# A change to a kernel

A Trainium2 kernel in Tile for eight cores. Each change is traced through the code before it is run; then its result is given, and at the end why.

## The inputs

From the reference program:

~~~python
kernel_name = 'mk_sandwich_d1_jaxref_r4_061a62'
~~~

The reference program's inputs, by name, type and shape, before any split over the cores:

~~~text
L0_attn_hidden_states: bfloat16 [2, 1024, 512]
L0_attn_w_qkv: bfloat16 [512, 1536]
L0_attn_b_qkv: bfloat16 [1536]
L0_attn_w_proj: bfloat16 [512, 512]
L0_attn_b_proj: bfloat16 [512]
L0_ffn_gate_w: bfloat16 [8, 512]
L0_ffn_w1: bfloat16 [8, 352, 512]
L0_ffn_w2: bfloat16 [8, 512, 352]
L0_ffn_w3: bfloat16 [8, 352, 512]
L0_ffn_sw1: bfloat16 [352, 512]
L0_ffn_sw2: bfloat16 [512, 352]
L0_ffn_sw3: bfloat16 [352, 512]
L0_ffn_expert_bias: bfloat16 [8]
~~~

## The kernel

This version passes the check below.

~~~python
import numpy as np
import concourse.bass as bass
from concourse import mybir
BF = mybir.dt.bfloat16
F32 = mybir.dt.float32
ACTF = mybir.ActivationFunctionType
ALU = mybir.AluOpType
G8 = [list(range(8))]
NH = 16
def input_shard_spec():
    s8 = ("core_a", "core_b", "hbm")
    return {
        "L0_ffn_w1": (s8, None, None),
        "L0_ffn_w2": (s8, None, None),
        "L0_ffn_w3": (s8, None, None),
        "L0_ffn_sw1": (s8, None),
        "L0_ffn_sw2": (s8, None),
        "L0_ffn_sw3": (s8, None),
    }
def _bf_pieces(v):
    import ml_dtypes
    v = v.astype(np.float32)
    out = []
    for _ in range(3):
        p = v.astype(ml_dtypes.bfloat16)
        out.append(p)
        v = v - p.astype(np.float32)
    return out
def _alibi_tables():
    import ml_dtypes
    S = 1024
    ka = np.zeros((4, 128, S), ml_dtypes.bfloat16)
    qa = np.zeros((4, 128, S), ml_dtypes.bfloat16)
    start = 2.0 ** (-0.5)
    for g in range(4):
        for i in range(4):
            slope = np.float64(np.float32(start * start ** (4 * g + i)))
            v = np.float32(32.0 * slope * np.arange(S))
            vq = np.float32(32.0 * slope * (np.arange(S) + 64))
            for j, (p, pq) in enumerate(zip(_bf_pieces(v), _bf_pieces(vq))):
                r0 = (32, 0, 96, 64)[i] + j
                ka[g, r0] = p
                qa[g, r0] = 1.0
                ka[g, r0 + 3] = 1.0
                qa[g, r0 + 3] = -pq
    return ka, qa
def kernel(tc, ins, outs):
    import ml_dtypes
    nc = tc.nc
    x = ins["L0_attn_hidden_states"]
    out = outs[0]
    ka_np, qa_np = _alibi_tables()
    kqa_d = nc.inline_tensor(np.ascontiguousarray(np.stack([ka_np, qa_np], axis=2)), name="alibi_kq")
    mk = np.zeros((128, 132), np.float32)
    mk[:, 0:128] = np.eye(128)
    mk[:, 128] = (np.arange(128) // 32) % 2 == 0
    mk[:, 129] = 1 - mk[:, 128]
    mk[:, 130] = mk[:, 129]
    mk[:, 131] = mk[:, 128]
    cst_d = nc.inline_tensor(mk.astype(ml_dtypes.bfloat16), name="consts")
    from contextlib import ExitStack
    with ExitStack() as st:
        cp = st.enter_context(tc.sbuf_pool(name="const", bufs=1))
        pp = st.enter_context(tc.psum_pool(name="ps", bufs=2))
        fst = ExitStack()
        fp = fst.enter_context(tc.sbuf_pool(name="front", bufs=1))
        wp = fst.enter_context(tc.sbuf_pool(name="work", bufs=2))
        pid = nc.partition_id()
        b = pid // 4
        g = pid % 4
        xt = fp.tile([128, 8, 512], BF, name="xt")
        xf = x[:, :, :].rearrange("b s d -> (b s) d")
        def load_x(t0, n):
            nc.sync.dma_start(out=xt[:, t0:t0 + n, :],
                              in_=xf[bass.ds(b * 1024 + 128 * t0, 128 * n), :].rearrange("(t p) d -> p t d", p=128))
        w1n = fp.tile([128, 3, 512], BF, name="w1n")
        w3n = fp.tile([128, 3, 512], BF, name="w3n")
        def load_w(wn, nm, eng):
            eng.dma_start(out=wn[:, 0:2, :], in_=ins[nm][0, 0:256, :].rearrange("(r p) d -> p r d", p=128))
            eng.dma_start(out=wn[0:96, 2, :], in_=ins[nm][0, 256:352, :])
        cst = cp.tile([128, 132], BF, name="cst")
        nc.scalar.dma_start(out=cst[:], in_=cst_d[:, :])
        ident = cst[:, 0:128]
        load_w(w1n, "L0_ffn_w1", nc.scalar)
        warm = cp.tile([128, 8], F32, name="warm")
        load_x(0, 2)
        load_x(2, 2)
        bqk = cp.tile([128, 2, 1], BF, name="bqk")
        bv = ins["L0_attn_b_qkv"][:].rearrange("(j c o) -> j c o", j=3, o=1)
        for j in range(2):
            nc.gpsimd.dma_start(out=bqk[:, j, :], in_=bv[j, bass.ds(g * 128, 128), :])
        bvb = fp.tile([128, 128], BF, name="bvb")
        nc.gpsimd.dma_start(out=bvb[:], in_=bv[2, bass.ds(g * 128, 128), :].rearrange("c o -> o c").to_broadcast([128, 128]))
        wq = fp.tile([128, 4, 3, 128], BF, name="wq")
        wqv = ins["L0_attn_w_qkv"][:, :].rearrange("(k p) (j c) -> p k j c", p=128, j=3)
        for j in range(3):
            nc.sync.dma_start(out=wq[:, :, j, :], in_=wqv[:, :, j, bass.ds(g * 128, 128)])
        kqaug = fp.tile([128, 2, 1024], BF, name="kqaug")
        nc.sync.dma_start(out=kqaug[:], in_=kqa_d[:, :, :, :].rearrange("g p j s -> (g p) j s")[bass.ds(g * 128, 128), :, :])
        load_x(4, 2)
        load_x(6, 2)
        load_w(w3n, "L0_ffn_w3", nc.sync)
        s13n = fp.tile([44, 2, 512], BF, name="s13n")
        nc.sync.dma_start(out=s13n[:, 0, :], in_=ins["L0_ffn_sw1"][:, :])
        nc.sync.dma_start(out=s13n[:, 1, :], in_=ins["L0_ffn_sw3"][:, :])
        w2n = fp.tile([128, 4, 352], BF, name="w2n")
        nc.sync.dma_start(out=w2n[:], in_=ins["L0_ffn_w2"][0, :, :].rearrange("(r p) h -> p r h", p=128))
        s2n = fp.tile([64, 352], BF, name="s2n")
        nc.sync.dma_start(out=s2n[:], in_=ins["L0_ffn_sw2"][:, :])
        gn = cp.tile([8, 512], BF, name="gn")
        nc.sync.dma_start(out=gn[:], in_=ins["L0_ffn_gate_w"][:, :])
        wpj = cp.tile([128, 4, 512], BF, name="wpj")
        nc.sync.dma_start(out=wpj[:], in_=ins["L0_attn_w_proj"][:, :].rearrange("(k p) c -> p k c", p=128))
        bpj = cp.tile([128, 512], BF, name="bpj")
        ebias = cp.tile([128, 8], BF, name="ebias")
        nc.sync.dma_start(out=ebias[:], in_=ins["L0_ffn_expert_bias"][:].rearrange("(o c) -> o c", o=1).to_broadcast([128, 8]))
        xo = cp.tile([128, 2, 512], BF, name="xo")
        nc.sync.dma_start(out=xo[:], in_=x[:, bass.ds(pid * 128, 128), :].rearrange("b p d -> p b d"))
        mhalf = cp.tile([128, 8], F32, name="mhalf")
        nc.gpsimd.memset(mhalf[:], -0.5)
        nc.gpsimd.memset(bpj[:], 0.0)
        nc.sync.dma_start(out=bpj[0:1, :], in_=ins["L0_attn_b_proj"][:].rearrange("(o c) -> o c", o=1))
        V1 = fp.tile([128, 8, 4, 33], BF, name="V1")
        my2 = cp.tile([128, 3, 576], BF, name="my2")
        nc.gpsimd.memset(my2[:, 2, :], 0.0)
        row0 = cp.tile([128, 128], BF, name="row0")
        nc.gpsimd.memset(row0[:], 0.0)
        nc.gpsimd.memset(row0[0:1, :], 1.0)
        msk = fp.tile([128, 4], F32, name="msk")
        zz = fp.tile([128, 512], BF, name="zz")
        nc.vector.memset(zz[:], 0.0)
        nc.vector.memset(warm[:], 0.0)
        nc.vector.memset(V1[:, :, :, 32:33], 1.0)
        nc.scalar.activation(warm[:, 0:1], warm[:, 1:2], ACTF.Exp)
        nc.gpsimd.tensor_copy(msk[:], cst[:, 128:132])
        def stats(src, mv):
            s6 = wp.tile([128, 6], F32, name="bn6", tag="bn6", bufs=3)
            nc.vector.bn_stats(s6[:], src)
            nc.vector.bn_aggr(mv, s6[:])
        def rstd(out_, var, n):
            ve = wp.tile([128, 2], F32, name="ve", bufs=4)
            nc.vector.tensor_scalar(ve[:, 0:n], var, 1e-5, None, ALU.add)
            nc.gpsimd.tensor_tensor(out_, ve[:, 0:n], mhalf[:, 0:n], ALU.pow)
        xT = fp.tile([128, 4, 1024], BF, name="xT")
        qkT = fp.tile([128, 2, 2, 1024], BF, name="qkT")
        bxy = cp.tile([128, 2, 2], F32, name="bxy")
        aug = fp.tile([128, 2, 2, 1024], BF, name="aug")
        mvs = [fp.tile([128, 2, 2], F32, name=f"mv1_{c}") for c in range(4)]
        rs = [fp.tile([128, 2], F32, name=f"r1_{c}") for c in range(4)]
        xns = [fp.tile([128, 2, 512], BF, name=f"xn{c}") for c in range(4)]
        pqs = [None] * 4
        def f_stats(c):
            for i in range(2):
                stats(xt[:, 2 * c + i, :], mvs[c][:, i, :])
            rstd(rs[c][:], mvs[c][:, :, 1:2].rearrange("p a o -> p (a o)"), 2)
        def f_norm(c):
            for i in range(2):
                nc.vector.tensor_scalar(xns[c][:, i, :], xt[:, 2 * c + i, :], mvs[c][:, i, 0:1], rs[c][:, i:i + 1], ALU.subtract, ALU.mult)
        def f_tr(c):
            tg = dict(tag="big", bufs=3) if c < 2 else dict(tag="ms", bufs=1)
            pt = pp.tile([128, 2, 4, 128], BF, name="ptx", **tg)
            for i in range(2):
                for k in range(4):
                    nc.tensor.transpose(pt[:, i, k, :], xns[c][:, i, 128 * k:128 * k + 128], ident)
            dst = xT[:, :, 256 * c:256 * c + 256].rearrange("p k (i q) -> p i k q", i=2)
            if c == 1:
                nc.scalar.copy(dst, pt[:])
            else:
                nc.vector.tensor_copy(dst, pt[:])
        def f_proj(c, parts=(0, 1, 2)):
            cs = slice(256 * c, 256 * c + 256)
            if parts[0] == 0:
                pqs[c] = pp.tile([128, 4, 256], F32, name="pq", tag="big", bufs=3)
            pq = pqs[c]
            for j in parts:
                if j < 2:
                    for k in range(4):
                        nc.tensor.matmul(pq[:, j, :], wq[:, k, j, :], xT[:, k, cs], start=(k == 0), stop=(k == 3))
                else:
                    for i in range(2):
                        t = 2 * c + i
                        for k in range(4):
                            nc.tensor.matmul(pq[:, 2, 128 * i:128 * i + 128], xT[:, k, 128 * t:128 * t + 128], wq[:, k, 2, :],
                                             start=(k == 0), stop=(k == 3))
        def f_bias():
            for j in range(2):
                nc.gpsimd.tensor_scalar(bxy[:, j, :], msk[:, 0:2], bqk[:, j, :], None, ALU.mult)
        def f_aug(c0, c1):
            gs = slice(256 * c0, 256 * c1)
            for w in range(2):
                nc.scalar.activation(aug[:, 0, w, gs], kqaug[:, 1, gs], ACTF.Identity, scale=msk[:, 2 + w:3 + w], bias=bxy[:, 0, w:w + 1])
                nc.gpsimd.tensor_scalar(aug[:, 1, w, gs], kqaug[:, 0, gs], msk[:, 2 + w:3 + w], bxy[:, 1, w:w + 1], ALU.mult, ALU.add)
        def f_evac(c):
            cs = slice(256 * c, 256 * c + 256)
            pq = pqs[c]
            for w in range(2):
                for j in range(2):
                    nc.vector.scalar_tensor_tensor(qkT[:, j, w, cs], pq[:, j, :], msk[:, w:w + 1], aug[:, j, w, cs], ALU.mult, ALU.add)
            nc.vector.tensor_tensor(V1[:, 2 * c:2 * c + 2, :, 0:32],
                                    pq[:, 2, :].rearrange("p (t h d) -> p t h d", t=2, h=4),
                                    bvb[:].rearrange("p (o h d) -> p o h d", o=1, h=4).to_broadcast([128, 2, 4, 32]), ALU.add)
        attnT = cp.tile([128, 8, 128], BF, name="attnT")
        steps = [(c, kb) for c in range(4) for kb in range(2 * c + 2)]
        PTs, pvts, pvbs = {}, {}, {}
        def filler(n):
            c, kb = steps[n]
            if kb > 0:
                nc.tensor.matmul(pvbs[c][:, 264:456], zz[:, 0:128], zz[:, 0:192], start=False, stop=True, skip_group_check=True)
        def a_qk(n):
            c, kb = steps[n]
            off = max(0, kb - 2 * c) * 128
            PT = wp.tile([128, 4, 256], BF, name="PT", bufs=4)
            PTs[n] = PT
            sc = pp.tile([128, 4, 256], F32, name="sc", tag="big", bufs=3)
            ks = slice(128 * kb, 128 * kb + 128)
            qs = slice(256 * c + off, 256 * c + 256)
            for w in range(2):
                for rg in range(2):
                    hs = slice(64 * rg, 64 * rg + 64)
                    nc.tensor.matmul(sc[:, 2 * rg + w, off:], qkT[hs, 1, w, ks], qkT[hs, 0, w, qs], start=True, stop=True,
                                     tile_position=(64 * rg, 0), skip_group_check=True)
            nc.scalar.activation(PT[:, :, off:], sc[:, :, off:], ACTF.Exp, scale=1.0 / 32)
            if kb >= 2 * c:
                nc.gpsimd.affine_select(PT[:, :, off:off + 128], PT[:, :, off:off + 128], pattern=[[0, 4], [1, 128]],
                                        compare_op=ALU.is_ge, fill=0.0, base=0, channel_multiplier=-1)
        def a_pv(n):
            c, kb = steps[n]
            off = max(0, kb - 2 * c) * 128
            PT = PTs.pop(n)
            if kb == 0:
                pvbs[c] = pp.tile([128, 512], F32, name="pvt", tag="pv", bufs=1)
                pvts[c] = pvbs[c][:, 0:264].rearrange("p (j h d) -> p j h d", j=2, h=4)
            pvt = pvts[c]
            for j in range(off // 128, 2):
                for h in range(4):
                    nc.tensor.matmul(pvt[:, j, h, :], PT[:, h, 128 * j:128 * j + 128], V1[:, kb, h, :],
                                     start=(kb == 0 and j == 0 and h == 0), stop=(kb == 2 * c + j), skip_group_check=True)
        ans = {}
        def a_norm(c):
            pvt = pvts[c]
            rc = wp.tile([128, 2, 4, 1], F32, name="rc")
            nc.vector.reciprocal(rc[:], pvt[:, :, :, 32:33])
            an = wp.tile([128, 2, 4, 32], BF, name="an")
            ans[c] = an
            nc.vector.tensor_tensor(an[:], pvt[:, :, :, 0:32], rc[:].to_broadcast([128, 2, 4, 32]), ALU.mult)
        def a_out(c):
            pt = pp.tile([128, 2, 128], BF, name="pta", tag="ms", bufs=1)
            for j in range(2):
                nc.tensor.transpose(pt[:, j, :], ans[c][:, j, :, :].rearrange("p h d -> p (h d)"), ident)
            nc.vector.tensor_copy(attnT[:, 2 * c:2 * c + 2, :], pt[:])
        my13 = cp.tile([128, 4, 792], BF, name="my13")
        def weights13(a):
            wn = (w1n, w3n)[a]
            pt = pp.tile([128, 2, 4, 128], BF, name="ptw", tag="big", bufs=3)
            for r in range(2):
                for k in range(4):
                    nc.tensor.transpose(pt[:, r, k, :], wn[:, r, 128 * k:128 * k + 128], ident)
            nc.scalar.copy(my13[:, :, 352 * a:352 * a + 256].rearrange("p k (r c) -> p r k c", r=2), pt[:])
        def weights13b():
            pt = pp.tile([128, 2, 4, 128], BF, name="ptw2", tag="big", bufs=3)
            for a, wn in enumerate((w1n, w3n)):
                for k in range(4):
                    nc.tensor.transpose(pt[:, a, k, 0:96], wn[0:96, 2, 128 * k:128 * k + 128], ident[0:96, 0:96])
            nc.scalar.copy(my13[:, :, 0:704].rearrange("p k (a c) -> p a k c", a=2)[:, :, :, 256:352], pt[:, :, :, 0:96])
            pt = pp.tile([128, 2, 4, 44], BF, name="ptw3", tag="ms", bufs=1)
            for a in range(2):
                for k in range(4):
                    nc.tensor.transpose(pt[:, a, k, :], s13n[:, a, 128 * k:128 * k + 128], ident[0:44, 0:44])
            nc.scalar.copy(my13[:, :, 704:792].rearrange("p k (a c) -> p a k c", a=2), pt[:])
        def weights2(d):
            pt = pp.tile([128, 3, 128], BF, name="pt2", tag="ms", bufs=1)
            w = 128 if d < 4 else 64
            for h in range(3):
                n = 128 if h < 2 else 96
                src = w2n[:, d, 128 * h:128 * h + n] if d < 4 else s2n[:, 128 * h:128 * h + n]
                nc.tensor.transpose(pt[0:n, h, 0:w], src, ident[0:w, 0:w])
            nc.vector.tensor_copy(my2[:, 0:2, 128 * d:128 * d + w], pt[:, 0:2, 0:w])
            nc.vector.tensor_copy(my2[0:96, 2, 128 * d:128 * d + w], pt[0:96, 2, 0:w])
        all13 = [cp.tile([128, 8, 2 * 792], BF, name=f"all13_{i}") for i in range(2)]
        all2 = cp.tile([128, 8, 3 * 576], BF, name="all2")
        def gather(dst, src, stream):
            with tc.collective(replica_groups=G8, shared_outs=[dst], sems=1, stream=stream) as cc:
                (recv,) = cc.sems
                inc = cc.remote_dma_broadcast_einops(dst, src, remote_sem=recv, repeat="R p f -> S p R f")
                cc.wait_inc(recv, inc, acquire=[dst])
        W13 = [a[:].rearrange("p e (k c) -> p e k c", k=2) for a in all13]
        W2 = all2[:].rearrange("p e (k c) -> p e k c", k=3)
        gT = cp.tile([128, 4, 8], BF, name="gT")
        ET = mybir.EngineType
        with tc.manual_schedule(engines={ET.PE, ET.DVE, ET.Activation, ET.Pool}):
            def warmup(n, w=512):
                pw = pp.tile([128, 512], F32, name="pw", tag="ms", bufs=1)
                for _ in range(n):
                    nc.tensor.matmul(pw[:, 0:w], zz[:, 0:128], zz[:, 0:w], start=True, stop=True, skip_group_check=True)
            warmup(8)
            weights13(0)
            f_stats(0)
            f_stats(1)
            warmup(9)
            f_norm(0)
            f_tr(0)
            f_bias()
            f_norm(1)
            warmup(1)
            f_proj(0)
            f_aug(0, 1)
            f_tr(1)
            f_aug(1, 2)
            f_stats(2)
            f_evac(0)
            f_stats(3)
            f_proj(1)
            a_qk(0)
            a_qk(1)
            f_evac(1)
            with tc.collective(replica_groups=G8, shared_outs=[all13[0][:], all13[1][:]], sems=2) as cc:
                weights13(1)
                weights13b()
                f_norm(2)
                a_qk(2)
                a_qk(3)
                f_tr(2)
                f_norm(3)
                f_aug(2, 4)
                a_pv(0)
                a_pv(1)
                for i, (dst, src) in enumerate(((all13[0], my13[:, 0:2, :]), (all13[1], my13[:, 2:4, :]))):
                    inc = cc.remote_dma_broadcast_einops(dst[:], src.rearrange("p a c -> p (a c)"), remote_sem=cc.sems[i], repeat="R p f -> S p R f")
                    cc.wait_inc(cc.sems[i], inc, acquire=[dst[:]])
                a_norm(0)
                f_proj(2)
                f_tr(3)
                f_evac(2)
                for n in range(4, 20):
                    a_qk(n)
                    if n == 5:
                        f_proj(3)
                        f_evac(3)
                    if n >= 5:
                        filler(n - 3)
                        a_pv(n - 3)
                    if n == 7:
                        a_out(0)
                    if n - 3 in (5, 11):
                        a_norm(1 if n - 3 == 5 else 2)
                    if n - 4 in (5, 11):
                        a_out(1 if n - 4 == 5 else 2)
                    if 11 <= n < 16:
                        weights2(n - 11)
            a_pv(17)
            a_pv(18)
            a_pv(19)
            a_norm(3)
            a_out(3)
            recvT = cp.tile([128, 8, 128], BF, name="recvT")
            with tc.collective(replica_groups=G8, shared_outs=[recvT[:]], sems=1, stream="attn") as cc:
                (recv,) = cc.sems
                inc = cc.remote_dma_broadcast_einops(recvT[:], attnT[:], remote_sem=recv, rearrange="R p (S s) c -> S p (R s) c", sizes={"s": 1})
                cc.wait_inc(recv, inc, acquire=[recvT[:]])
            gather(all2[:], my2[:].rearrange("p a c -> p (a c)"), "w2")
        fst.close()
        cp = st.enter_context(tc.sbuf_pool(name="back", bufs=1))
        wp = st.enter_context(tc.sbuf_pool(name="work2", bufs=2))
        pt = pp.tile([128, 4, 8], BF, name="ptg", tag="ms", bufs=1)
        for k in range(4):
            nc.tensor.transpose(pt[:, k, :], gn[:, 128 * k:128 * k + 128], ident[0:8, 0:8])
        nc.vector.tensor_copy(gT[:], pt[:])
        def ln_stats(src):
            mv = wp.tile([128, 2], F32, name="mvx", bufs=4)
            stats(src, mv[:])
            r = wp.tile([128, 1], F32, name="rx", bufs=4)
            rstd(r[:], mv[:, 1:2], 1)
            return mv, r
        x2 = cp.tile([128, 2, 512], BF, name="x2")
        fin = cp.tile([128, 2, 8, 512], BF, name="fin")
        for t in range(2):
            py = pp.tile([128, 512], F32, name="py", tag="ms", bufs=1)
            nc.tensor.matmul(py[:], row0[:], bpj[:], start=True, stop=False)
            for k in range(4):
                nc.tensor.matmul(py[:], recvT[:, 4 * t + k, :], wpj[:, k, :], start=False, stop=(k == 3))
            mv, r = ln_stats(py[:])
            x1 = wp.tile([128, 512], F32, name="x1")
            nc.vector.tensor_scalar(x1[:], py[:], mv[:, 0:1], r[:], ALU.subtract, ALU.mult)
            nc.vector.tensor_tensor(x1[:], x1[:], xo[:, t, :], ALU.add)
            mv, r = ln_stats(x1[:])
            hf = wp.tile([128, 512], F32, name="hf")
            nc.vector.tensor_scalar(hf[:], x1[:], mv[:, 0:1], r[:], ALU.subtract, ALU.mult)
            hh = wp.tile([128, 2, 512], BF, name="hh")
            nc.vector.tensor_copy(hh[:, 0, :], hf[:])
            nc.vector.tensor_tensor(hh[:, 1, :], hf[:], hh[:, 0, :], ALU.subtract)
            hT = wp.tile([128, 8, 128], BF, name="hT")
            pt = pp.tile([128, 8, 128], BF, name="pth", tag="ms", bufs=1)
            for k in range(8):
                nc.tensor.transpose(pt[:, k, :], hh[:, k // 4, 128 * (k % 4):128 * (k % 4) + 128], ident)
            nc.vector.tensor_copy(hT[:], pt[:])
            pl = pp.tile([128, 8], F32, name="pl", tag="ms", bufs=1)
            for k in range(8):
                nc.tensor.matmul(pl[:], hT[:, k, :], gT[:, k % 4, :], start=(k == 0), stop=(k == 7))
            sg = wp.tile([128, 8], F32, name="sg")
            nc.scalar.activation(sg[:], pl[:], ACTF.Tanh, scale=0.5)
            nc.vector.tensor_scalar(sg[:], sg[:], 0.5, 0.5, ALU.mult, ALU.add)
            sb = wp.tile([128, 8], F32, name="sb")
            nc.vector.tensor_tensor(sb[:], sg[:], ebias[:], ALU.add)
            m8 = wp.tile([128, 8], F32, name="m8")
            nc.vector.max(m8[:], sb[:])
            coef = wp.tile([128, 8], F32, name="coef")
            nc.vector.scalar_tensor_tensor(coef[:], sb[:], m8[:, 1:2], sg[:], ALU.is_ge, ALU.mult)
            po = pp.tile([128, 512], F32, name="po", tag="pv", bufs=1)
            for e in range(9):
                pab = pp.tile([128, 2, 512], F32, name="pab", tag="big", bufs=3)
                for a in range(2):
                    for k in range(4):
                        if e < 8:
                            rhs = W13[k // 2][:, e, k % 2, 352 * a:352 * a + 352]
                        else:
                            rhs = W13[k // 2][:, :, k % 2, 704 + 44 * a:704 + 44 * a + 44]
                        nc.tensor.matmul(pab[:, a, 0:352], hT[:, k, :], rhs, start=(k == 0), stop=(k == 3))
                si = wp.tile([128, 352], BF, name="si")
                hd = wp.tile([128, 352], BF, name="hd")
                if e < 8:
                    nc.scalar.activation(si[:], pab[:, 0, 0:352], ACTF.Silu, scale=coef[:, e:e + 1])
                    nc.vector.scalar_tensor_tensor(hd[:], pab[:, 1, 0:352], coef[:, e:e + 1], si[:], ALU.mult, ALU.mult)
                else:
                    nc.scalar.activation(si[:], pab[:, 0, 0:352], ACTF.Silu)
                    nc.vector.tensor_tensor(hd[:], pab[:, 1, 0:352], si[:], ALU.mult)
                pt = pp.tile([128, 3, 128], BF, name="pthd", tag="ms", bufs=1)
                for m in range(3):
                    n = 128 if m < 2 else 96
                    nc.tensor.transpose(pt[0:n, m, :], hd[:, 128 * m:128 * m + n], ident)
                hdT = wp.tile([128, 3, 128], BF, name="hdT")
                nc.vector.tensor_copy(hdT[:, 0:2, :], pt[:, 0:2, :])
                nc.vector.tensor_copy(hdT[0:96, 2, :], pt[0:96, 2, :])
                for m in range(3):
                    n = 128 if m < 2 else 96
                    rhs = W2[0:n, e, m, 0:512] if e < 8 else W2[0:n, :, m, 512:576]
                    nc.tensor.matmul(po[:], hdT[0:n, m, :], rhs, start=(e == 0 and m == 0), stop=(e == 8 and m == 2))
            mv, r = ln_stats(po[:])
            xf2 = wp.tile([128, 512], F32, name="xf2")
            nc.vector.tensor_scalar(xf2[:], po[:], mv[:, 0:1], r[:], ALU.subtract, ALU.mult)
            nc.vector.tensor_tensor(x2[:, t, :], xf2[:], x1[:], ALU.add)
            gather(fin[:, t, :, :], x2[:, t, :], None)
            nc.sync.dma_start(out=out[t, :, :].rearrange("(s p) d -> p s d", p=128), in_=fin[:, t, :, :])
~~~

## The check

Each version is built for the chip and then run in the instruction-level simulator with its race detector on. The run must end, and the outputs must be finite and agree with the reference within bounds. A version can fail by a data race, a semaphore race, a deadlock, NaN or inf, wrong values, a read of memory that it has not written, or a refusal by the build. The simulator fills memory that was never written with NaN and refuses most reads of bytes that still belong to an earlier tile. Tile gives a tile its slot at its first write; tiles of one tag take their slots in the order in which the code first writes them, while other ready work may be reordered; a deadlock over slots is found when the kernel is built. The race detector takes semaphore waits and drains, with what follows from them, as order. Queue order serves between TensorE's matmuls and transposes, except in the row-tile case below; on another engine it does not order a compute instruction's write after an earlier compute instruction's read, whatever the distance. It also counts as data races, when nothing orders them, two engines on one PSUM bank and 32-partition quadrant, reads included; two matmuls from different row tiles of one tiling mode into one bank and quadrant; and two Pool instructions in which different Q7 cores both read or both write the same 16 partitions, the cores being counted from each operand's start partition. A wait on an engine's compute instruction covers its earlier compute instructions. Most reads of SBUF or PSUM bytes last written under another tensor's name are refused, padding included.

## Change 1, to the kernel above

~~~diff
--- before.py
+++ after.py
@@ -3,6 +3,7 @@
 from concourse import mybir
 BF = mybir.dt.bfloat16
 F32 = mybir.dt.float32
+I32 = mybir.dt.int32
 ACTF = mybir.ActivationFunctionType
 ALU = mybir.AluOpType
 G8 = [list(range(8))]
@@ -61,8 +62,8 @@
     from contextlib import ExitStack
     with ExitStack() as st:
         cp = st.enter_context(tc.sbuf_pool(name="const", bufs=1))
-        pp = st.enter_context(tc.psum_pool(name="ps", bufs=2))
         fst = ExitStack()
+        pp = fst.enter_context(tc.psum_pool(name="ps", bufs=2))
         fp = fst.enter_context(tc.sbuf_pool(name="front", bufs=1))
         wp = fst.enter_context(tc.sbuf_pool(name="work", bufs=2))
         pid = nc.partition_id()
@@ -126,6 +127,12 @@
         row0 = cp.tile([128, 128], BF, name="row0")
         nc.gpsimd.memset(row0[:], 0.0)
         nc.gpsimd.memset(row0[0:1, :], 1.0)
+        iotab = cp.tile([128, 256], BF, name="iotab")
+        iota8 = cp.tile([128, 8], F32, name="iota8")
+        iota5 = cp.tile([128, 512], F32, name="iota5")
+        ones = cp.tile([128, 128], BF, name="ones")
+        ltri = cp.tile([128, 128], BF, name="ltri")
+        sis = [cp.tile([128, 3, 256], BF, name=f"si{i}") for i in range(3)]
         msk = fp.tile([128, 4], F32, name="msk")
         zz = fp.tile([128, 512], BF, name="zz")
         nc.vector.memset(zz[:], 0.0)
@@ -347,10 +354,23 @@
                         a_out(1 if n - 4 == 5 else 2)
                     if 11 <= n < 16:
                         weights2(n - 11)
+                    if n == 16:
+                        pg = pp.tile([128, 4, 8], BF, name="ptg", tag="ms", bufs=1)
+                        for k in range(4):
+                            nc.tensor.transpose(pg[:, k, :], gn[:, 128 * k:128 * k + 128], ident[0:8, 0:8])
+                        nc.vector.tensor_copy(gT[:], pg[:])
+            nc.gpsimd.iota(iota5[:], [[1, 512]], base=0, channel_multiplier=0, allow_small_or_imprecise_dtypes=True)
+            nc.gpsimd.iota(iota8[:], [[1, 8]], base=0, channel_multiplier=0, allow_small_or_imprecise_dtypes=True)
+            nc.gpsimd.iota(iotab[:], [[1, 256]], base=0, channel_multiplier=0, allow_small_or_imprecise_dtypes=True)
+            nc.gpsimd.memset(ones[:], 1.0)
+            nc.gpsimd.affine_select(ltri[:], ones[:], pattern=[[1, 128]], compare_op=ALU.is_gt, fill=0.0, base=0, channel_multiplier=-1)
             a_pv(17)
             a_pv(18)
             a_pv(19)
             a_norm(3)
+            nc.scalar.activation(warm[:, 0:1], warm[:, 1:2], ACTF.Silu)
+            for i in range(3):
+                nc.vector.memset(sis[i][:], 0.0)
             a_out(3)
             recvT = cp.tile([128, 8, 128], BF, name="recvT")
             with tc.collective(replica_groups=G8, shared_outs=[recvT[:]], sems=1, stream="attn") as cc:
@@ -361,82 +381,228 @@
         fst.close()
         cp = st.enter_context(tc.sbuf_pool(name="back", bufs=1))
         wp = st.enter_context(tc.sbuf_pool(name="work2", bufs=2))
-        pt = pp.tile([128, 4, 8], BF, name="ptg", tag="ms", bufs=1)
-        for k in range(4):
-            nc.tensor.transpose(pt[:, k, :], gn[:, 128 * k:128 * k + 128], ident[0:8, 0:8])
-        nc.vector.tensor_copy(gT[:], pt[:])
-        def ln_stats(src):
-            mv = wp.tile([128, 2], F32, name="mvx", bufs=4)
-            stats(src, mv[:])
-            r = wp.tile([128, 1], F32, name="rx", bufs=4)
-            rstd(r[:], mv[:, 1:2], 1)
-            return mv, r
+        pp = st.enter_context(tc.psum_pool(name="ps2", bufs=1))
+        def bank(shape, dt=F32, name="bk"):
+            return pp.tile(shape, dt, name=name, tag="w", bufs=6)
+        nm = lambda m: 128 if m < 2 else 96
+        x1 = cp.tile([128, 2, 512], F32, name="x1")
+        hf = cp.tile([128, 2, 512], F32, name="hf")
+        hh = cp.tile([128, 2, 2, 512], BF, name="hh")
+        hT = cp.tile([128, 2, 8, 128], BF, name="hT")
         x2 = cp.tile([128, 2, 512], BF, name="x2")
         fin = cp.tile([128, 2, 8, 512], BF, name="fin")
-        for t in range(2):
-            py = pp.tile([128, 512], F32, name="py", tag="ms", bufs=1)
-            nc.tensor.matmul(py[:], row0[:], bpj[:], start=True, stop=False)
-            for k in range(4):
-                nc.tensor.matmul(py[:], recvT[:, 4 * t + k, :], wpj[:, k, :], start=False, stop=(k == 3))
-            mv, r = ln_stats(py[:])
-            x1 = wp.tile([128, 512], F32, name="x1")
-            nc.vector.tensor_scalar(x1[:], py[:], mv[:, 0:1], r[:], ALU.subtract, ALU.mult)
-            nc.vector.tensor_tensor(x1[:], x1[:], xo[:, t, :], ALU.add)
-            mv, r = ln_stats(x1[:])
-            hf = wp.tile([128, 512], F32, name="hf")
-            nc.vector.tensor_scalar(hf[:], x1[:], mv[:, 0:1], r[:], ALU.subtract, ALU.mult)
-            hh = wp.tile([128, 2, 512], BF, name="hh")
-            nc.vector.tensor_copy(hh[:, 0, :], hf[:])
-            nc.vector.tensor_tensor(hh[:, 1, :], hf[:], hh[:, 0, :], ALU.subtract)
-            hT = wp.tile([128, 8, 128], BF, name="hT")
-            pt = pp.tile([128, 8, 128], BF, name="pth", tag="ms", bufs=1)
-            for k in range(8):
-                nc.tensor.transpose(pt[:, k, :], hh[:, k // 4, 128 * (k % 4):128 * (k % 4) + 128], ident)
-            nc.vector.tensor_copy(hT[:], pt[:])
-            pl = pp.tile([128, 8], F32, name="pl", tag="ms", bufs=1)
-            for k in range(8):
-                nc.tensor.matmul(pl[:], hT[:, k, :], gT[:, k % 4, :], start=(k == 0), stop=(k == 7))
-            sg = wp.tile([128, 8], F32, name="sg")
-            nc.scalar.activation(sg[:], pl[:], ACTF.Tanh, scale=0.5)
-            nc.vector.tensor_scalar(sg[:], sg[:], 0.5, 0.5, ALU.mult, ALU.add)
-            sb = wp.tile([128, 8], F32, name="sb")
-            nc.vector.tensor_tensor(sb[:], sg[:], ebias[:], ALU.add)
-            m8 = wp.tile([128, 8], F32, name="m8")
-            nc.vector.max(m8[:], sb[:])
-            coef = wp.tile([128, 8], F32, name="coef")
-            nc.vector.scalar_tensor_tensor(coef[:], sb[:], m8[:, 1:2], sg[:], ALU.is_ge, ALU.mult)
-            po = pp.tile([128, 512], F32, name="po", tag="pv", bufs=1)
-            for e in range(9):
-                pab = pp.tile([128, 2, 512], F32, name="pab", tag="big", bufs=3)
-                for a in range(2):
+        Pt = cp.tile([128, 2, 8, 256], BF, name="Pt")
+        STt = cp.tile([128, 2, 512], BF, name="STt")
+        stmp = cp.tile([128, 512], BF, name="stmp")
+        Sb = cp.tile([128, 4, 256], BF, name="Sb")
+        ybT = cp.tile([128, 4, 768], BF, name="ybT")
+        ysb = cp.tile([128, 4, 512], BF, name="ysb")
+        def ln2(srcs, tag):
+            mv = cp.tile([128, 2, 2], F32, name="mv" + tag)
+            r = cp.tile([128, 2], F32, name="r" + tag)
+            for t in range(2):
+                stats(srcs[t], mv[:, t, :])
+            rstd(r[:], mv[:, :, 1:2].rearrange("p a o -> p (a o)"), 2)
+            return mv, r
+        with tc.manual_schedule(engines={ET.PE, ET.DVE, ET.Activation, ET.Pool}):
+            po = pp.tile([128, 2, 512], F32, name="po", tag="po", bufs=1)
+            pys = []
+            for t in range(2):
+                py = bank([128, 512])
+                nc.tensor.matmul(py[:], row0[:], bpj[:], start=True, stop=False)
+                for k in range(4):
+                    nc.tensor.matmul(py[:], recvT[:, 4 * t + k, :], wpj[:, k, :], start=False, stop=(k == 3))
+                pys.append(py)
+            mv1, r1 = ln2([p[:] for p in pys], "a")
+            for t in range(2):
+                nc.vector.scalar_tensor_tensor(x1[:, t, :], pys[t][:], r1[:, t:t + 1], xo[:, t, :], ALU.mult, ALU.add)
+            mv2, r2 = ln2([x1[:, t, :] for t in range(2)], "b")
+            nb2 = cp.tile([128, 2], F32, name="nb2")
+            nc.vector.scalar_tensor_tensor(nb2[:], mv2[:, :, 0:1].rearrange("p a o -> p (a o)"), -1.0, r2[:], ALU.mult, ALU.mult)
+            for t in range(2):
+                nc.scalar.activation(hh[:, t, 0, :], x1[:, t, :], ACTF.Identity, scale=r2[:, t:t + 1], bias=nb2[:, t:t + 1])
+                nc.vector.tensor_scalar(hf[:, t, :], x1[:, t, :], r2[:, t:t + 1], nb2[:, t:t + 1], ALU.mult, ALU.add)
+            for t in range(2):
+                nc.vector.tensor_tensor(hh[:, t, 1, :], hf[:, t, :], hh[:, t, 0, :], ALU.subtract)
+            for w in range(2):
+                for t in range(2):
+                    pt = bank([128, 4, 128], BF)
                     for k in range(4):
-                        if e < 8:
-                            rhs = W13[k // 2][:, e, k % 2, 352 * a:352 * a + 352]
-                        else:
-                            rhs = W13[k // 2][:, :, k % 2, 704 + 44 * a:704 + 44 * a + 44]
-                        nc.tensor.matmul(pab[:, a, 0:352], hT[:, k, :], rhs, start=(k == 0), stop=(k == 3))
-                si = wp.tile([128, 352], BF, name="si")
-                hd = wp.tile([128, 352], BF, name="hd")
-                if e < 8:
-                    nc.scalar.activation(si[:], pab[:, 0, 0:352], ACTF.Silu, scale=coef[:, e:e + 1])
-                    nc.vector.scalar_tensor_tensor(hd[:], pab[:, 1, 0:352], coef[:, e:e + 1], si[:], ALU.mult, ALU.mult)
-                else:
-                    nc.scalar.activation(si[:], pab[:, 0, 0:352], ACTF.Silu)
-                    nc.vector.tensor_tensor(hd[:], pab[:, 1, 0:352], si[:], ALU.mult)
-                pt = pp.tile([128, 3, 128], BF, name="pthd", tag="ms", bufs=1)
+                        nc.tensor.transpose(pt[:, k, :], hh[:, t, w, 128 * k:128 * k + 128], ident)
+                    if w == 0:
+                        nc.scalar.copy(hT[:, t, 0:4, :], pt[:])
+                    else:
+                        nc.vector.tensor_copy(hT[:, t, 4:8, :], pt[:])
+            pl = bank([128, 2, 8])
+            for t in range(2):
+                for k in range(8):
+                    nc.tensor.matmul(pl[:, t, :], hT[:, t, k, :], gT[:, k % 4, :], start=(k == 0), stop=(k == 7))
+            th = cp.tile([128, 2, 8], F32, name="th")
+            nc.scalar.activation(th[:], pl[:], ACTF.Tanh, scale=0.5)
+            hds = []
+            for t in range(2):
+                pa = bank([128, 352])
+                pb = bank([128, 352])
+                for a, p_ in enumerate((pa, pb)):
+                    for k in range(4):
+                        nc.tensor.matmul(p_[:], hT[:, t, k, :], W13[k // 2][:, :, k % 2, 704 + 44 * a:704 + 44 * a + 44], start=(k == 0), stop=(k == 3))
+                hds.append((pa, pb))
+            sg = cp.tile([128, 2, 8], F32, name="sg")
+            nc.vector.tensor_scalar(sg[:], th[:], 0.5, 0.5, ALU.mult, ALU.add)
+            sb = cp.tile([128, 2, 8], F32, name="sb")
+            nc.vector.tensor_tensor(sb[:], sg[:], ebias[:].rearrange("p (o e) -> p o e", o=1).to_broadcast([128, 2, 8]), ALU.add)
+            m8 = cp.tile([128, 2, 8], F32, name="m8")
+            ix = cp.tile([128, 2, 8], mybir.dt.uint32, name="ix")
+            for t in range(2):
+                nc.vector.max(m8[:, t, :], sb[:, t, :])
+            for t in range(2):
+                nc.vector.max_index(ix[:, t, :], m8[:, t, :], sb[:, t, :])
+            ixf = cp.tile([128, 2, 2, 1], F32, name="ixf")
+            nc.vector.tensor_copy(ixf[:], ix[:, :, 0:2].rearrange("p t (j o) -> p t j o", o=1))
+            io8 = iota8[:].rearrange("p (a b e) -> p a b e", a=1, b=1).to_broadcast([128, 2, 2, 8])
+            e12 = cp.tile([128, 2, 2, 8], F32, name="e12")
+            nc.vector.tensor_tensor(e12[:], io8, ixf[:].to_broadcast([128, 2, 2, 8]), ALU.is_equal)
+            g12 = cp.tile([128, 2, 2, 8], F32, name="g12")
+            nc.vector.tensor_tensor(g12[:], io8, ixf[:].to_broadcast([128, 2, 2, 8]), ALU.is_gt)
+            selc = cp.tile([128, 2, 16], BF, name="selc")
+            nc.vector.tensor_tensor(selc[:, :, 0:8], e12[:, :, 0, :], e12[:, :, 1, :], ALU.add)
+            nc.vector.tensor_tensor(selc[:, :, 8:16], g12[:, :, 0, :], g12[:, :, 1, :], ALU.add)
+            coef = cp.tile([128, 2, 8], F32, name="coef")
+            nc.vector.tensor_tensor(coef[:], selc[:, :, 0:8], sg[:], ALU.mult)
+            pr = bank([128, 32])
+            nc.tensor.matmul(pr[:, 0:8], ltri[:], selc[:, 0, 0:8], start=True, stop=True, skip_group_check=True)
+            nc.tensor.matmul(pr[:, 8:16], ltri[:], selc[:, 1, 0:8], start=True, stop=False, skip_group_check=True)
+            nc.tensor.matmul(pr[:, 8:16], ones[:], selc[:, 0, 0:8], start=False, stop=True, skip_group_check=True)
+            nc.tensor.matmul(pr[:, 16:32], ones[:], selc[:, 0, :], start=True, stop=False, skip_group_check=True)
+            nc.tensor.matmul(pr[:, 16:32], ones[:], selc[:, 1, :], start=False, stop=True, skip_group_check=True)
+            rk = cp.tile([128, 4, 8], F32, name="rk")
+            nc.vector.tensor_copy(rk[:], pr[:].rearrange("p (a e) -> p a e", a=4))
+            ci = cp.tile([1, 2, 8], I32, name="ci")
+            nc.vector.tensor_scalar(ci[:, 0, :], rk[0:1, 2, :], 1.0, None, ALU.max)
+            nc.vector.tensor_copy(ci[:, 1, :], rk[0:1, 3, :])
+            for e in range(8):
+                nc.vector.tensor_scalar(Pt[:, 0, e, :], iotab[:], rk[:, 0, e:e + 1], coef[:, 0, e:e + 1], ALU.is_equal, ALU.mult)
+                eng = nc.vector if e < 3 else nc.gpsimd
+                eng.tensor_scalar(Pt[:, 1, e, :], iotab[:], rk[:, 1, e:e + 1], coef[:, 1, e:e + 1], ALU.is_equal, ALU.mult)
+            _, wid = nc.values_load_multi_w_load_instructions(ci[0:1, 0, :], engines=(ET.PE, ET.Activation, ET.DVE), min_val=1, max_val=256,
+                                                              skip_runtime_bounds_check_because="an expert's count on a core is clamped to at least 1 and is at most its 256 tokens")
+            _, offs = nc.values_load_multi_w_load_instructions(ci[0:1, 1, :], engines=(ET.Activation,), min_val=0, max_val=512,
+                                                               skip_runtime_bounds_check_because="offsets are prefix sums of counts that total 512")
+            shT = []
+            for t in range(2):
+                pa, pb = hds[t]
+                si = wp.tile([128, 352], BF, name="ssi")
+                nc.scalar.activation(si[:], pa[:], ACTF.Silu)
+                hd = wp.tile([128, 352], BF, name="shd")
+                nc.vector.tensor_tensor(hd[:], pb[:], si[:], ALU.mult)
+                pt = bank([128, 3, 128], BF)
                 for m in range(3):
-                    n = 128 if m < 2 else 96
-                    nc.tensor.transpose(pt[0:n, m, :], hd[:, 128 * m:128 * m + n], ident)
-                hdT = wp.tile([128, 3, 128], BF, name="hdT")
+                    nc.tensor.transpose(pt[0:nm(m), m, :], hd[:, 128 * m:128 * m + nm(m)], ident)
+                hdT = cp.tile([128, 3, 128], BF, name=f"shT{t}")
                 nc.vector.tensor_copy(hdT[:, 0:2, :], pt[:, 0:2, :])
                 nc.vector.tensor_copy(hdT[0:96, 2, :], pt[0:96, 2, :])
+                shT.append(hdT)
+            def shared2(t):
                 for m in range(3):
-                    n = 128 if m < 2 else 96
-                    rhs = W2[0:n, e, m, 0:512] if e < 8 else W2[0:n, :, m, 512:576]
-                    nc.tensor.matmul(po[:], hdT[0:n, m, :], rhs, start=(e == 0 and m == 0), stop=(e == 8 and m == 2))
-            mv, r = ln_stats(po[:])
-            xf2 = wp.tile([128, 512], F32, name="xf2")
-            nc.vector.tensor_scalar(xf2[:], po[:], mv[:, 0:1], r[:], ALU.subtract, ALU.mult)
-            nc.vector.tensor_tensor(x2[:, t, :], xf2[:], x1[:], ALU.add)
-            gather(fin[:, t, :, :], x2[:, t, :], None)
+                    nc.tensor.matmul(po[:, t, :], shT[t][0:nm(m), m, :], W2[0:nm(m), :, m, 512:576], start=(m == 0), stop=False, skip_group_check=True)
+            xgs, hids = {}, {}
+            psr = [nc.tensor.shape_register(i) for i in range(8)]
+            asr = [nc.scalar.shape_register(i) for i in range(2)]
+            vsr = [nc.vector.shape_register(i) for i in range(2)]
+            def gather_e(e):
+                nc.tensor.move_shape([psr[0]], [[(1, wid[e])]])
+                nc.scalar.move_shape([asr[0]], [[(256, 2), (1, wid[e])]])
+                nc.vector.move_shape([vsr[0]], [[(256, 2), (1, wid[e])]])
+                xg = wp.tile([128, 4, 256], BF, name="xg", bufs=3)
+                xgs[e] = xg
+                for kk in range(2):
+                    pg = bank([128, 2, 256])
+                    for k in (2 * kk, 2 * kk + 1):
+                        for t in range(2):
+                            nc.tensor.matmul(pg[:, k % 2, :].shape_from_register(psr[0]), hh[:, t, 0, 128 * k:128 * k + 128],
+                                             Pt[:, t, e, :].shape_from_register(psr[0]), start=(t == 0), stop=(t == 1), skip_group_check=True)
+                    o_, i_ = xg[:, 2 * kk:2 * kk + 2, :], pg[:]
+                    if kk == 0:
+                        nc.scalar.activation(o_.shape_from_register(asr[0]), i_.shape_from_register(asr[0]), ACTF.Copy)
+                    else:
+                        nc.vector.tensor_copy(o_.shape_from_register(vsr[0]), i_.shape_from_register(vsr[0]))
+            def ffn1(e):
+                xg = xgs.pop(e)
+                nc.tensor.move_shape([psr[1]], [[(1, wid[e])]])
+                nc.scalar.move_shape([asr[1]], [[(1, wid[e])]])
+                hid = wp.tile([128, 3, 256], BF, name="hid", bufs=3)
+                hids[e] = hid
+                si = sis[e % 3]
+                for m in range(3):
+                    n = 128
+                    pf = bank([128, 2, 256])
+                    for a in range(2):
+                        for k in range(4):
+                            nc.tensor.matmul(pf[0:n, a, :].shape_from_register(psr[1]), W13[k // 2][:, e, k % 2, 352 * a + 128 * m:352 * a + 128 * m + n],
+                                             xg[:, k, :].shape_from_register(psr[1]), start=(k == 0), stop=(k == 3), skip_group_check=True)
+                    nc.scalar.activation(si[0:n, m, :].shape_from_register(asr[1]), pf[0:n, 0, :].shape_from_register(asr[1]), ACTF.Silu)
+                    nc.vector.tensor_tensor(hid[0:n, m, :], pf[0:n, 1, :], si[0:n, m, :], ALU.mult)
+            def ffn2(e):
+                hid = hids.pop(e)
+                nc.tensor.move_shape([psr[2]], [[(1, wid[e])]])
+                for dd in range(2):
+                    pz = bank([128, 2, 256])
+                    for d in (2 * dd, 2 * dd + 1):
+                        for m in range(3):
+                            n = 128
+                            nc.tensor.matmul(pz[:, d % 2, :].shape_from_register(psr[2]), W2[0:n, e, m, 128 * d:128 * d + 128],
+                                             hid[0:n, m, :].shape_from_register(psr[2]), start=(m == 0), stop=(m == 2), skip_group_check=True)
+                    nc.scalar.copy(ybT[:, 2 * dd:2 * dd + 2, bass.ds(offs[e], 256)], pz[:])
+            gather_e(0)
+            gather_e(1)
+            slot = cp.tile([128, 2, 1, 8], F32, name="slot")
+            nc.vector.tensor_tensor(slot[:].rearrange("p t o e -> p t (o e)"), rk[:, 0:2, :], rk[:, 3:4, :].to_broadcast([128, 2, 8]), ALU.add)
+            nc.vector.tensor_tensor(e12[:], e12[:], slot[:].to_broadcast([128, 2, 2, 8]), ALU.mult)
+            s12 = cp.tile([128, 2, 2], F32, name="s12")
+            nc.vector.tensor_reduce(s12[:], e12[:], mybir.AxisListType.X, ALU.add)
+            for e in range(8):
+                ffn1(e)
+                if e == 1:
+                    shared2(0)
+                    shared2(1)
+                if e >= 1:
+                    ffn2(e - 1)
+                if e + 2 < 8:
+                    gather_e(e + 2)
+                if e == 3:
+                    for t in range(2):
+                        nc.gpsimd.tensor_scalar(STt[:, t, :], iota5[:], s12[:, t, 0:1], None, ALU.is_equal)
+                        nc.gpsimd.tensor_scalar(stmp[:], iota5[:], s12[:, t, 1:2], None, ALU.is_equal)
+                        nc.gpsimd.tensor_tensor(STt[:, t, :], STt[:, t, :], stmp[:], ALU.add)
+            pt = bank([128, 4, 256], BF)
+            for t in range(2):
+                for j in range(4):
+                    nc.tensor.transpose(pt[:, j, 128 * t:128 * t + 128], STt[:, t, 128 * j:128 * j + 128], ident)
+            nc.vector.tensor_copy(Sb[:], pt[:])
+            ffn2(7)
+            for j in range(4):
+                pt = bank([128, 4, 128], BF)
+                for k in range(4):
+                    nc.tensor.transpose(pt[:, k, :], ybT[:, k, 128 * j:128 * j + 128], ident)
+                if j % 2 == 0:
+                    nc.vector.tensor_copy(ysb[:, j, :], pt[:].rearrange("p k c -> p (k c)"))
+                else:
+                    nc.scalar.copy(ysb[:, j, :], pt[:].rearrange("p k c -> p (k c)"))
+            for t in range(2):
+                for j in range(4):
+                    nc.tensor.matmul(po[:, t, :], Sb[:, j, 128 * t:128 * t + 128], ysb[:, j, :], start=False, stop=(j == 3), skip_group_check=True)
+            m1r = cp.tile([128, 2], F32, name="m1r")
+            nc.vector.tensor_tensor(m1r[:], mv1[:, :, 0:1].rearrange("p a o -> p (a o)"), r1[:], ALU.mult)
+            for t in range(2):
+                mv4 = cp.tile([128, 2], F32, name=f"mv4{t}")
+                r4 = cp.tile([128, 1], F32, name=f"r4{t}")
+                nb4 = cp.tile([128, 1], F32, name=f"nb4{t}")
+                stats(po[:, t, :], mv4[:])
+                rstd(r4[:], mv4[:, 1:2], 1)
+                nc.vector.tensor_scalar(nb4[:], mv4[:, 0:1], r4[:], m1r[:, t:t + 1], ALU.mult, ALU.add)
+                xs = wp.tile([128, 512], F32, name="xs")
+                nc.vector.scalar_tensor_tensor(xs[:], po[:, t, :], r4[:], x1[:, t, :], ALU.mult, ALU.add)
+                nc.vector.tensor_scalar(x2[:, t, :], xs[:], nb4[:], None, ALU.subtract)
+                gather(fin[:, t, :, :], x2[:, t, :], None)
+        for t in range(2):
             nc.sync.dma_start(out=out[t, :, :].rearrange("(s p) d -> p s d", p=128), in_=fin[:, t, :, :])
~~~

### Trace

1. The diff in order.
   - `I32` is added, and `pp` moves from `st` to `fst`, so pool "ps" closes with the front.
   - New const tiles are `iotab`, `iota8`, `iota5`, `ones`, `ltri` and three `sis` of [128, 3, 256].
   - The `gT` transposes move to n == 16, tag "ms".
   - Pool builds the iotas and `ltri`; ScalarE preloads Silu; VectorE zeroes `sis`.
   - A new PSUM pool "ps2" has tag "w" (6 buffers) and tag "po".
   - The back half becomes routed: top two, ranks, counts in registers, gather by matmul, `ffn1`, `ffn2` with register widths, and a scatter through `ybT`.

2. PSUM banks. `po` is [128, 2, 512] fp32, 4096 bytes, two banks. Tag "w" has six one-bank slots, and [128, 4, 256] in bf16 is 2048 bytes. The total is 8 banks. Pool "ps" had 3×2 + 1 + 1 = 8 and closes first at `fst.close()`. The sum fits exactly.

3. SBUF. Const grows by 512 + 32 + 2048 + 256 + 256 + 4608 bytes, about 7.5 KiB. Const is near 110 KiB and front with work near 71 KiB, below 208 KiB. The back pool, with `fin` 16 KiB and `Pt` 8 KiB, takes space that front gave back. No tight sum appears.

4. Slots in the opening. Two `py` and four `pt` fill six slots. `pl` then needs `py0`, freed after `x1`. `pa`, `pb` of t = 0 and t = 1 take the next four, and `pr` the sixth. All their readers stand earlier than the next claim or do not need a later slot. The `shT` transposes reuse `pl`'s slot, read by the Tanh. Can a cycle form? In `ffn1` each `pf` is read directly after its matmuls, and in `ffn2` each `pz` likewise, so no cycle is found.

5. Accumulation bits. In `pr`, columns 8:16 start and finish before columns 16:32 start, so the later bit clear hurts nothing. In `pg`, each k finishes t = 0, 1 before the next k. In `pf`, a = 0 ends before a = 1 begins. `po[:, t, :]` is a bank per t; `shared2` starts it, and the closing matmuls use `start=False`. This matches the rule in the Trainium skill's "PSUM — Partial Sum Buffer" that a first matmul clears the whole bank's bits.

6. Routing arithmetic. `ltri` holds 1 where j > p, so `ltri` transposed times the selection counts earlier tokens: an exclusive rank. For t = 1 the `ones` matmul adds all of t = 0. `selc[:, :, 8:16]` counts choices below e, so `pr[:, 24:32]` gives prefix offsets, at most 512. `iotab` in bf16 is exact to 255. An unselected token has coefficient 0 in `Pt`. The largest `offs[e]` plus 256 is 768, the width of `ybT`. Each later expert overwrites the previous tail, so columns 0 to 511 end correct if the data written is.

7. LayerNorm rewriting. `x1` omits the subtraction of mean × r1, a constant along the row; the second norm ignores it, and `m1r` is subtracted at the end through `nb4`. Using the coefficient in `Pt` scales both branches of the FFN, as the old code's `scale=coef` and `coef` multiply did. The arithmetic stands.

8. Padding with n = 128 at m = 2. For a = 0 columns 256:384 and for a = 1 columns 608:736 lie inside 792 and were gathered. Rows 96:128 of `hid[:, 2, :]` are therefore finite extra values. In `ffn2` they meet rows 96:128 of `W2` at m = 2, zeroed by `nc.gpsimd.memset(my2[:, 2, :], 0.0)` before the broadcast. They add nothing.

9. Pool chain. The `stmp` writes, the add and the second pass run on the same partitions from the same start, so each Q7 core keeps its own 16; Tile orders the reuse. `ones` then `affine_select` is likewise by partition. None of the new Pool calls names a PSUM tile; `rk`, `coef`, `s12` are SBUF. This closes.

10. Does every read of a register-width tile stay within its written width? In `gather_e`, matmuls write `wid[e]` columns of `pg`, and both copies use `(256, 2), (1, wid[e])`. `xg` is read at `wid[e]` as well. Closed for the gather.

11. `ffn1`. Matmuls write `pf[0:n, a, :].shape_from_register(psr[1])`, width `wid[e]`, about 64 when 512 choices spread over 8 experts. Silu reads `pf[0:n, 0, :]` at that width. The next line is `nc.vector.tensor_tensor(hid[0:n, m, :], pf[0:n, 1, :], si[0:n, m, :], ALU.mult)`, with no register: it reads all 256 columns. For width 64 it reads `pf` bytes 1024 to 2047, while only 1024 to 1279 were written by this tile. `si`'s tail is covered by the `sis` memset. Who wrote `pf`'s tail?

12. The slot's previous holders. With six slots in rotation, the allocations are `py`×2, `pt`×4, `pl`, `pa`/`pb`×4, `pr`, two `shT` transposes, four `pg`, then the first `pf`. The first `pf` is number 19 counted from 1, slot 1 if rotation is strict, last used by a `shT` `pt`-type or `pg` tile. Whichever slot is chosen, bytes 1280 to 2047 were last written under another tile's name (`py` filled a whole bank), or under no name in this pool. No memset of `pf` exists, and no line in `ffn1` writes `pf` beyond `wid[e]`.

13. Does the zero in `si` rescue it? On values, a finite leftover times 0 is 0, and `ffn2` reads `hid` only at `wid[e]`. Yet the check refuses most reads of bytes last written under another tensor's name, whatever the value does later. The remaining escape is a tracker that credits a register-width write with its full static pattern, which the printed lines do not show. The Trainium skill does not say how that is credited.

14. `ffn2` repeats the pattern: matmuls fill `wid[e]` of each 256, and `nc.scalar.copy(ybT[:, 2 * dd:2 * dd + 2, bass.ds(offs[e], 256)], pz[:])` reads both halves in full. It would be met after the first `ffn1`. The overwriting of `ybT` tails repairs values, not the read itself.

15. Weighing. Banks, space, accumulation, routing and padding all close. The full-width read of `pf` occurs for any expert with fewer than 256 tokens, on every schedule, and comes first at `ffn1(0)` with m = 0; `pz` follows. The forecast is a refused read of stale PSUM bytes, with a pass left possible if register-width writes count as the full tile.

Verdict before the run: it reads memory that it has not written, or goes out of bounds (chance of passing: 30 in 100).

### Result

The version read memory that it had not written, or went out of bounds.

~~~text
concourse.bass_interp.WorkerFailure: Worker process crashed during simulation: 1 (exit code 1), 2 (exit code 1), 3 (exit code 1), 4 (exit code 1), 5 (exit code 1), 6 (exit code 1), 7 (exit code 1), 8 (exit code 1)
Worker 1 raised RuntimeError: Attempt to read data for psum tensor bk_1166 (id: 69) accessed memory that's potentially conflicting with
- sc_789 (line 221, id: 48)
(The other workers' errors are in this exception's `raised`, and on stderr.)
~~~

## Trying a fix

Step 11 found it: `bk_1166` is most likely the first `pf` (the 21st PSUM tile after the last `sc`, matching ids 69 and 48), and its unwritten tail still belongs to `sc_789`. Step 14's `pz` has the same slip. Each tile must fill itself before its full-width read.

~~~diff
--- before.py
+++ after.py
@@ -537,4 +537,5 @@
                     n = 128
                     pf = bank([128, 2, 256])
+                    nc.vector.memset(pf[:], 0.0)
                     for a in range(2):
                         for k in range(4):
@@ -548,4 +549,5 @@
                 for dd in range(2):
                     pz = bank([128, 2, 256])
+                    nc.vector.memset(pz[:], 0.0)
                     for d in (2 * dd, 2 * dd + 1):
                         for m in range(3):
~~~

Each `pf` and `pz` now owns all 2048 bytes of its bank before the matmuls, whose `start=True` overwrites the zeros in the live columns. The tails read as zero, so `hid` and `ybT` get finite values. No space is added, and every slot's earlier readers still stand earlier in the code, so no cycle is expected. The risk is a fault in the later routed code that the first one hid, such as the dynamic `ybT` offset. A pass is likelier than not. Chance of passing: 74 in 100.

The patched version passed the check.

The run confirms that two full-width memsets end the refusal for this check; the patched version was not run on a chip. It does not show that `pz` alone would have been refused, since no run tested that hunk by itself. The patch only quiets the check: the columns that reach the output come out the same with and without the memsets. It keeps the routed design, and the matmuls of all 40 `pf` and `pz` tiles now wait for a VectorE memset.

## Why change 1 failed

The rule comes from the check: most reads of bytes last written under another tensor's name are refused. The eight counts total 512, so they cannot all be 256 and some tail is always unwritten. Before the change, the matmuls of `pab` wrote columns 0:352 and both readers took exactly those. By the code a chip is not harmed: `ffn2` reads `hid` only to `wid[e]`, each later expert's copy overwrites the previous tail in `ybT`, and `ybT` columns from 512 are never read.

On a chip. Only the checker objects to this; by the code and the pages no harm to the result on a chip follows (not run).

The trace in hindsight. The forecast was right. Step 11 decided it: the register-width write beside "it reads all 256 columns". Step 4 is false where "The `shT` transposes reuse `pl`'s slot": in its own rotation they are tiles 13 and 14, so the second takes the slot of `pa` for t = 0, freed by its Silu.

Step 13's "a finite leftover times 0 is 0" covers only experts 0 to 2: `sis[e % 3]` is reused, so from e = 3 a tail may hold expert e − 3's Silu. In the patched version the zero comes from `pf` itself.

Step 15's "comes first at `ffn1(0)` with m = 0" fits the ids in the message. Under step 12's strict rotation tile 19 would lie behind a `py`, whereas the message names `sc`, so the slots were likely not taken in strict rotation.

The result answers step 13's doubt: the register-width writes were likely not credited as full.

To carry over. When a change makes writes of a PSUM tile register-sized, compare each reader's width with the writer's, and ask under which name the remaining bytes of that bank were last written. That the surplus is later thrown away does not satisfy this check.
